# A change to a kernel

A Trainium2 kernel in raw Bass. Each change is traced through the code before it is run; then its result is given, and at the end why.

## The inputs

The reference program's inputs, by name, type and shape:

~~~text
x: float32 [32, 64, 1024]
itok_B_0_15: int32 [32]
itok_B_3_7: int32 [32]
L0_cond_weights: float32 [16, 64, 64]
L0_ffn_weight: float32 [1024, 1024]
L0_ffn_lora_A: float32 [8, 1024, 16]
L0_ffn_lora_B: float32 [8, 16, 1024]
L0_ffn_gw1: float32 [32, 1024]
L0_ffn_gb1: float32 [32]
L0_ffn_ln_gamma: float32 [32]
L0_ffn_ln_beta: float32 [32]
L0_ffn_gw2: float32 [8, 32]
L0_ffn_gb2: float32 [8]
L1_cond_weight: float32 [8, 1024, 1024]
L1_ffn_w_gate: float32 [2752, 1024]
L1_ffn_w_up: float32 [2752, 1024]
L1_ffn_w_down: float32 [1024, 2752]
~~~

## The kernel

This version passes the check below. Parts that the changes do not touch are left out, as marked.

~~~python
from contextlib import ExitStack
import concourse.bass as bass
from concourse import mybir
F32 = mybir.dt.float32
F16 = mybir.dt.float16
I8 = mybir.dt.int8
I32 = mybir.dt.int32
U8 = mybir.dt.uint8
I16 = mybir.dt.int16
ALU = mybir.AluOpType
ACT = mybir.ActivationFunctionType
X = mybir.AxisListType.X
ds = bass.ds
P = 128
NB, SEQ, D = 32, 64, 1024
NTOK = NB * SEQ
NT = NTOK // P
KC = D // P
H = D // 2
E, R, GH = 8, 16, 32
ER = E * R
CAPACITY = 3 * NTOK // E
NADP = 8
NSLOT = (NB + NADP) // 2
INNER = 2752
IC = (INNER + P - 1) // P
LAST = INNER - (IC - 1) * P
GRP = 512
HALF = GRP // 2
NP = IC // 2
NG = NTOK // GRP
TPG = GRP // P
READ_DUMMY, WRITE_DUMMY, SECOND_DUMMY = NB, NB + 2, NB + 3
ACT_COLS = (NB + 4) * SEQ
ACT_SCALE = 2.0 ** 4
WGT_SCALE = 2.0 ** 10
PROD = ACT_SCALE * WGT_SCALE
INTER_SCALE = 2.0 ** 4
ROUND = 1.5 * 2.0 ** 23 + 15360.0
BITS = 15360.0
LN_EPS = 1e-5
Q_EPS = 1e-5
QT = NT // 4
PIECE_G = 1280
NPIECE_G = -(-INNER * D // P // PIECE_G)
NMIX = 8
MIX_PAIR = (1, 0, 1, 0, 1, 0, 1, 0, 1, 2, 0, 1, 2, 0, 1, 2)
NGATE = 4
W0_PAIR = (3, 2, 3, 2, 3, 2, 0, 3)
FACTORS_AT = 6
NPIECE = 24
NBUF = 6
PIECE = -(-INNER * D // P * 2 // NPIECE)
F_PERM, F_POS, F_READ, F_WRITE, F_SECOND, F_RANK, F_ADP, F_CUM, F_USED, F_NEXT, F_COND = \
    0, 32, 64, 84, 104, 124, 144, 152, 160, 161, 181
NFIELD = 213
GATE_STEPS = ((1, 0, 0, True), (3, 3, 2, True), (4, 4, 1, True), (5, 5, 3, True),
              (2, 1, 0, False), (6, 2, 2, False), (0, 6, 3, False))
STEPS = ((1, 0, 0, True), (3, 3, 2, True), (4, 4, 1, True), (5, 5, 3, True),
         (0, 1, 0, False), (6, 2, 2, False), (2, 6, 3, False))
def build_program(nc, x, adapter_id, cond_id, cond_w, w0, lora_a, lora_b, gw1, gb1, ln_g, ln_b, gw2, gb2,
                  w1, w_gate, w_up, w_down, out):
    ctx = ExitStack()
    with ctx:
        def sb(name, shape, dt):
            return ctx.enter_context(nc.sbuf_tensor(name, shape, dt))
        def sem(name):
            return ctx.enter_context(nc.semaphore(name))
        w1s_dram = nc.dram_tensor("w1s_scratch", [NADP, KC, P, 2 * D], F16, kind="Internal").ap()
        x1_dram = nc.dram_tensor("x1_scratch", [NTOK, D], F32, kind="Internal").ap()
        wa_dram = nc.dram_tensor("wa_scratch", [NP, P, 2, 7 * H], F16, kind="Internal").ap()
        wb_dram = nc.dram_tensor("wb_scratch", [7, P, NP, H], F16, kind="Internal").ap()
        act_t = sb("act_t", [P, 2, KC, ACT_COLS], F16)
        region_q = sb("region_q", [P, 66 * 1024], U8)
        region_w = sb("region_w", [P, 80 * 1024], U8)
        def view(region, kb, dims, dt):
            n = 1
            for d in dims:
                n *= d
            at = int(kb * 1024)
            size = {F32: 4, I32: 4, F16: 2}[dt]
            v = region[:, at:at + n * size].bitcast(dt)
            names = "abcd"[:len(dims)]
            if len(dims) == 1:
                return v
            return v.rearrange(f"p ({' '.join(names)}) -> p {' '.join(names)}", **dict(zip(names, dims)))
# ... lines 87 to 89 left out
        x1_nat = [view(region_q, 40 + 4 * i, [D], F32) for i in range(2)]
        mix_nat = [view(region_q, kb, [D], F32) for kb in (32, 36, 48, 52, 16, 20, 24, 28)]
        gw1_nat = x1_nat[0]
        tmpw_t = view(region_q, 48, [2, NTOK], F16)
        lora_a_nat = view(region_q, 56, [P * R], F32)[0:E * KC]
        lora_spread = view(region_w, 40, [R * P], F32)[0:E * KC]
        lora_b_nat = x1_nat[1]
        lb = view(region_q, 60, [2, D], F16)
        w0_t = view(region_w, 0, [KC, 2, KC, P], F16)
        cond_bd = view(region_w, 32, [NT, P], F32)
        tmp = view(region_w, 40, [NT, ER + GH], F32)
        ag = view(region_w, 50, [2, KC, ER + GH], F16)
        gate_prod = view(region_w, 55, [QT, E, GH], F32)
        hid2 = view(region_w, 59, [NT, GH], F32)
        w1_t = region_w[:, 0:64 * 1024].bitcast(F16).rearrange("p (b s k o) -> p b s k o", b=2, s=2, k=KC)
        z_nat = [view(region_q, 58 + 4 * i, [D], F32) for i in range(2)]
        stat_in = [view(region_w, 64, [PIECE], F32), view(region_w, 72, [PIECE], F32), view(region_q, 32, [PIECE], F32),
                   view(region_q, 48, [PIECE], F32), view(region_q, 8, [PIECE], F32), view(region_q, 40, [PIECE], F32)]
        stat_gate = [view(region, kb, [PIECE_G], F32)
                     for region, kb in ((region_w, 64), (region_w, 69), (region_q, 48), (region_q, 53))]
        wq_gate = [view(region_q, 16, [D], F32), view(region_q, 0, [D], F32)]
        wq_up = [view(region_q, 20, [D], F32), view(region_q, 4, [D], F32)]
        wq_down = [view(region_q, 24, [D], F32), view(region_q, 44, [D], F32)]
        wd = view(region_q, 8, [8, H], F16)
        wa = [view(region_q, 28 + 8 * i, [8, H], F16) for i in range(2)]
        gate_s = [view(region_q, 48, [GRP], F32), view(region_w, 77, [GRP], F32)]
        st = [view(region_q, 50 + 8 * i, [8, HALF], F32) for i in range(2)]
        ring = [view(region_q, 14 * i, [2 * 7 * H], F16) for i in range(2)]
# ... lines 118 to 159 left out
        row = view(region_w, 76.0, [8, NT], F32)
# ... lines 161 to 163 left out
        pair = [ctx.enter_context(nc.psum_tensor(f"pair{i}", [P, D], F32)) for i in range(4)]
        def q_bank(ic, kind):
            return bank16((6, 7, 6 if isinstance(ic, int) and ic < 2 else 4)[kind])
        ix_ps = pair[0]
        def bank16(i):
            return pair[i // 2][:, (i % 2) * H:(i % 2 + 1) * H].bitcast(F16)
# ... lines 170 to 179 left out
        consts_ready = sem("consts_ready")
# ... lines 181 to 191 left out
        y_done = sem("y_done")
# ... lines 193 to 279 left out
        def loop(eng, start, end):
            return nc.Fori(start, end, engines=bass.OrderedEngineSet([eng.engine]), hint_back_edge=True)
        def wait_if(eng, sem, n):
            if not isinstance(n, int) or n > 0:
                eng.wait_ge(sem, n)
        def at(a, i):
            if isinstance(i, int):
                return a[:, i]
            names = "bcd"[:len(a.shape) - 2]
            return a[:, ds(i, 1)].rearrange(f"p x {' '.join(names)} -> p (x {names[0]}) {' '.join(names[1:])}")
        def chunked(a):
            return a.rearrange("p (k c) -> p k c", k=KC)
        def field(eng, at, i, hi, least=0):
            return eng.value_load(ixi[0:1, ds(at + i, 1)], min_val=least, max_val=hi)
        def fields(eng, at, n, hi):
            return nc.values_load_multi_w_load_instructions(ixi[0:1, ds(at, n)], engines=(eng.engine,), min_val=0,
                                                            max_val=hi)[1]
        wd_view = w_down.rearrange("(t p) i -> p t i", p=P)
        def load_q(eng, p, h, n, last=False):
            rows, cols = ((IC - 1) * P, LAST) if last else ((p + h * NP) * P, P)
            for kind, src in enumerate((w_gate, w_up)):
                if not isinstance(p, int) or n >= 2:
                    eng.wait_ge(q_turned[kind], n - 1)
                eng.dma_start((wq_gate, wq_up)[kind][h][0:cols, :], src[ds(rows, cols), :])\
                   .then_inc(wq_loaded[2 * kind + h], 16)
            if not isinstance(p, int) or n >= 2:
                eng.wait_ge(q_turned[2], n - 1)
            eng.dma_start(wq_down[h].rearrange("p (t i) -> p t i", t=KC)[:, :, 0:cols],
                          wd_view[:, :, ds((p + h * NP - 1) * P + P, cols)]).then_inc(wq_loaded[4 + h], 16)
        def store_wa(eng, p, h, n):
            eng.wait_ge(wa_ready, n + 1)
            eng.dma_start(wa_dram[ds(p, 1), :, h].rearrange("a p n -> (a p) n"),
                          wa[h][:, 1:8, :].rearrange("p a b -> p (a b)")).then_inc(wa_stored[h], 16)
        def store_wb(eng, p):
            eng.wait_ge(wb_ready, p + 1)
            eng.dma_start(wb_dram[:, :, ds(p, 1), :].rearrange("o p a d -> p o (a d)"), wd[:, 0:7, :])\
               .then_inc(wb_stored, 16)
        def bank(s, i):
            return pair[2 * s + i // 2][:, (i % 2) * H:(i % 2 + 1) * H]
        NPREP0 = KC
        INDEX_ALL = 8
        def gate_bank(t):
            return pair[(2, 2, 1)[t % 3]][:, (0, H, H)[t % 3]:(0, H, H)[t % 3] + ER + GH]
        def halves_at(a, p0, p1):
            return [a[:, :, ds(p * SEQ, SEQ)] for p in (p0, p1)]
        def piece_cols(p):
            return slice(p * PIECE_G, min((p + 1) * PIECE_G, INNER * D // P))
        FIRST_OPTIONAL = NSLOT - 3
        def piece_size(p):
            last = NPIECE // 2 - 1
            return PIECE if p % (last + 1) < last else INNER * D // P - last * PIECE
        def loads(t):
            return 16 * (t + 3)
        def stores(t):
            return 16 * t
        block = ctx.enter_context(nc.Block())
        @block.sync
        def _(sp):
            def load_w(rows, r, slot):
                if isinstance(r, int) and r < NPREP0:
                    wait_if(sp, w_transposed, r - 3)
                else:
                    sp.wait_ge(w_low, r - 3)
                sp.dma_start(w_nat[slot], rows).then_inc(w_loaded[slot], 16)
            def load_pair(dst, done, t):
                b0 = field(sp, F_PERM, 2 * t, NB - 1)
                b1 = field(sp, F_PERM, 2 * t + 1, NB - 1)
                sp.dma_start(dst[0:SEQ, :], x_rows[ds(b0 * SEQ, SEQ), :]).then_inc(done, 16)
                sp.dma_start(dst[SEQ:P, :], x_rows[ds(b1 * SEQ, SEQ), :]).then_inc(done, 16)
            def load_mix(t):
                wait_if(sp, y_done, t - NMIX + 1)
                sp.dma_start(mix_nat[t % NMIX], x_rows[t * P:(t + 1) * P, :]).then_inc(mix_loaded[t % NMIX], 16)
            def load_w0(r):
                load_w(w0[r * P:(r + 1) * P, :], r, r % 4)
            sp.dma_start(ixi[:, F_COND:F_COND + NB], cond_id.unsqueeze(0)).then_inc(cond_ids_loaded, 16)
            sp.dma_start(ids_row_i, adapter_id.partition_broadcast(NB)).then_inc(ids_loaded, 16)
            sp.dma_start(ids_col_i[:, 0:1], adapter_id.unsqueeze(1)).then_inc(ids_loaded, 16)
            for t in range(NT):
                if t < 6:
                    load_w0(t)
# ... lines 360 to 363 left out
                    sp.dma_start(lora_a_nat, lora_a.rearrange("e (k q) r -> (e k) (q r)", q=P)).then_inc(factors_loaded, 16)
                if t in (9, 11):
                    load_w0(6 + (t - 9) // 2)
            sp.dma_start(lora_b_nat, lora_b.rearrange("e r o -> (e r) o")).then_inc(factors_loaded, 16)
            sp.wait_ge(index_ready, INDEX_ALL)
            row_0 = field(sp, F_ADP, 0, NADP - 1) * D
            for o in range(4):
                load_w(w1_rows[ds(row_0 + o * P, P), :], NPREP0 + o, o)
            for t in range(2):
                sp.wait_ge(y_done, NT)
                load_pair(x_nat[t], x_loaded[t], t)
            for o in range(4, KC):
                load_w(w1_rows[ds(row_0 + o * P, P), :], NPREP0 + o, o - 4)
            def load_rank(r):
                if r == 0:
                    sp.wait_ge(tmpw_low, 2)
                    for s in range(4):
                        sp.wait_ge(w_stored[s], stores(2))
                sp.dma_start_transpose(w1_t[:, (r + 1) % 2].rearrange("p s k o -> p (s k) o"),
                                       w1s_dram[r].rearrange("o p n -> (o p) n")).then_inc(w1_loaded, 16)
            def layer0(i):
                for s in range(2):
                    t = 2 * i + s
                    sp.wait_ge(acc_released, t - 1)
                    load_pair(x_nat[s], x_loaded[s], t)
                    if isinstance(t, int) and t == 12:
                        load_rank(0)
                    used = field(sp, F_USED, 0, NADP)
                    row_i = field(sp, F_ADP, i, NADP - 1) * D
                    with sp.If(used > i):
                        for q in range(4):
                            load_w(w1_rows[ds(row_i + (4 * s + q) * P, P), :], NPREP0 + 4 * t + q, q)
# ... lines 396 to 440 left out
            def load_products(q, o):
                wait_if(sp, step_done, q - 1)
                sp.dma_start(ring_b[(q + 1) % 2], wb_dram[o]).then_inc(step_loaded[(q + 1) % 2], 16)
            def load_unit(q, u, s):
                sp.wait_ge(step_done, q - 1)
                sp.dma_start(ring[s], wa_dram[ds(u, 1)].rearrange("a p h n -> (a p) (h n)"))\
                  .then_inc(step_loaded[s], 16)
            def load_res(g):
                for tt in range(TPG):
                    if tt == 0:
                        sp.wait_ge(inter_low, NP * (g + 1))
                    wait_if(sp, out_stored[tt], 32 * g)
                    sp.dma_start(res[tt], x1_dram[(TPG * g + tt) * P:(TPG * g + tt + 1) * P, :])\
                      .then_inc(res_loaded[tt], 16)
            def store_out(g, tt, done, n):
                m = TPG * g + tt
                b0 = field(sp, F_PERM, 2 * m, NB - 1)
                b1 = field(sp, F_PERM, 2 * m + 1, NB - 1)
                sp.wait_ge(done, n)
                sp.dma_start(out_rows[ds(b0 * SEQ, SEQ), :], res[tt][0:SEQ, :]).then_inc(out_stored[tt], 16)
                sp.dma_start(out_rows[ds(b1 * SEQ, SEQ), :], res[tt][SEQ:P, :]).then_inc(out_stored[tt], 16)
            sp.wait_ge(wb_stored, 16 * NP)
            for kind in range(3):
# ... lines 464 to 495 left out
            for tt in range(TPG):
                sp.wait_ge(out_stored[tt], 32 * NG)
        @block.gpsimd
        def _(pool):
            pool.iota(iota_i[:, :], pattern=[[1, NB]], base=0, channel_multiplier=0).then_inc(consts_ready, 1)
            pool.iota(part_i[:, :], pattern=[[0, 1]], base=0, channel_multiplier=1).then_inc(consts_ready, 1)
            pool.memset(ones[:, :], 1.0).then_inc(consts_ready, 1)
            pool.memset(ident[:, :], 0.0).then_inc(consts_ready, 1)
            pool.memset(ident16[:, :], 0.0).then_inc(consts_ready, 1)
            pool.memset(cond_bd, 0.0).then_inc(consts_ready, 1)
            pool.wait_ge(consts_ready, 5)
            for m in (ident, ident16):
                pool.affine_select(out=m[:, :], in_=m[:, :], compare_op=ALU.not_equal, fill=1.0, base=0,
                                   pattern=[[-1, P]], channel_multiplier=1).then_inc(consts_ready, 1)
            def load_cond(i, c):
                cond = fields(pool, F_COND + 16 * i + 2 * c, 4, 15)
                for s in range(2):
                    wait_if(pool, cond_loaded[c + s], 32 * i if c > 0 else 0)
                    for h in range(2):
                        pool.dma_start(at(cond_bd[h * SEQ:(h + 1) * SEQ], 8 * i + c + s)[:, h * SEQ:(h + 1) * SEQ],
                                       cond_rows[ds(cond[2 * s + h] * SEQ, SEQ), :]).then_inc(cond_loaded[c + s], 16)
            pool.wait_ge(cond_ids_loaded, 16)
            pool.wait_ge(consts_ready, 8)
            for i in range(2):
                for c in range(2 - 2 * i, 8, 2):
                    load_cond(i, c)
            pool.memset(act_t[:, :, :, NTOK:ACT_COLS], 0.0).then_inc(consts_ready, 1)
            flat = [w.rearrange("a b -> (a b)").rearrange("(p n) -> p n", p=P) for w in (w_up, w_down)]
            def load_piece(p):
                n, at_p = piece_size(p), p % (NPIECE // 2) * PIECE
                wait_if(pool, stat_done, p - NBUF + 1)
                pool.dma_start(stat_in[p % NBUF][:, 0:n], flat[p // (NPIECE // 2)][:, at_p:at_p + n])\
                    .then_inc(stat_loaded[p % NBUF], 16)
# ... lines 529 to 547 left out
            def low_inter(g, u, s):
                pool.wait_ge(inter_high, g * NP + u + 1)
                pool.tensor_tensor(at(iop[:, 1], u), st[s][:, 0:7], at(iop[:, 0], u), ALU.subtract)\
                    .then_inc(inter_low, 1)
# ... lines 552 to 557 left out
        def _(pe):
            def transpose8(dst, src, idn):
                for k in range(KC):
                    mm = pe.transpose(dst[:, k * P:(k + 1) * P], src[:, k * P:(k + 1) * P], idn[:, :])
                return mm
            def prep(r, slot, loads, p, free):
                pe.wait_ge(w_loaded[slot], loads)
                if r == 6:
                    pe.wait_ge(y_low, 14)
                elif r == 7:
                    pe.wait_ge(ag_low, 2)
                else:
                    wait_if(pe, w_low, free)
                transpose8(pair[p], w_nat[slot], ident).then_inc(w_transposed, 1)
            def ix_sum(dst, lhs, rhs):
                return pe.matmul(dst, lhs, rhs, start=True, stop=True)
            def prep_w0(r):
                prep(r, r % 4, 16 * (r // 4 + 1), W0_PAIR[r], r - 1)
            def turn_factors():
                pe.wait_ge(w_low, 6)
                pe.wait_ge(factors_loaded, 32)
                for k in range(KC):
                    mm = pe.transpose(pair[2][:, k * GH:(k + 1) * GH], gw1_nat[0:GH, k * P:(k + 1) * P],
                                      ident[0:GH, 0:GH])
                mm.then_inc(factors_turned, 1)
                pe.wait_ge(lora_ready, 1)
                by_chunk = ident[0:E * KC, 0:E * KC].rearrange("p (e k) -> p k e", e=E)
                for r in range(R):
                    mm = pe.transpose(pair[3][:, r * E * KC:(r + 1) * E * KC], lora_spread[:, r * P:(r + 1) * P], by_chunk)
                mm.then_inc(factors_turned, 1)
            pe.wait_ge(consts_ready, 8)
            pe.wait_ge(index_sorted, 1)
            ix_sum(ix_ps[0:1, 0:NB], ix_part, ix_onehot)
            ix_sum(ix_ps[0:1, NB:2 * NB], ix_rank, ident[0:NB, 0:NB])
            ix_sum(ix_ps[0:NB, 64:96], ix_adp_b, ix_onehot)
            ix_sum(ix_ps[0:NB, 96:97], ix_onehot, ix_adp).then_inc(index_sum, 1)
            prep_w0(0)
            pe.wait_ge(index_sorted, 2)
            ix_sum(ix_ps[0:NB, 97:98], ix_lt, ix_start)
            ix_sum(ix_ps[0:NB, 98:99], ix_le, ix_new)
# ... lines 598 to 605 left out
            def mix(t):
                slot, s = t % NMIX, MIX_PAIR[t]
                pe.wait_ge(mix_loaded[slot], 16 * (t // NMIX + 1))
                pe.wait_ge(cond_first[t] if t < 2 else cond_loaded[t % 8], 32 * (t // 8 + 1 if t % 8 > 1 else 1))
                if s in MIX_PAIR[:t]:
                    pe.wait_ge(y_low, max(u for u in range(t) if MIX_PAIR[u] == s) + 1)
                elif s == 0:
                    pe.wait_ge(index_ready, INDEX_ALL)
                elif s == 2:
                    pe.wait_ge(ag_low, 1)
                for k in range(KC):
                    mm = pe.matmul(pair[s][:, k * P:(k + 1) * P], mix_nat[slot][:, k * P:(k + 1) * P],
                                   at(cond_bd, t), start=True, stop=True)
                mm.then_inc(y_done, 1)
            def gate(t):
                wait_if(pe, tmp_copied, t - 2)
                dst = gate_bank(t)
                n = 0
                for k in range(KC):
                    for a, b in ((0, 0), (0, 1), (1, 0)):
                        mm = pe.matmul(dst, act_t[:, a, k, ds(t * P, P)], ag[:, b, k, :],
                                       start=(n == 0), stop=(n == 3 * KC - 1))
                        n += 1
                mm.then_inc(tmp_done, 1)
            for t in range(NT):
                mix(t)
# ... lines 632 to 641 left out
            def main(t, s, q):
                if q == 0 and s < 3:
                    wait_if(pe, acc_released, t - 1)
                for k in (2 * q, 2 * q + 1):
                    for a, b in ((0, 0), (0, 1), (1, 0)):
                        for h in range(2):
                            pe.matmul(pair[s][:, h * H:(h + 1) * H], act_t[:, a, k, ds(t * P, P)],
                                      w0_t[:, 4 * h:4 * h + 4, b, k, :],
                                      start=(k == 0 and a + b == 0), stop=False)
            def lora(t, s):
                for a, b in ((0, 0), (0, 1), (1, 0)):
                    for h in range(2):
                        mm = pe.matmul(pair[s][:, h * H:(h + 1) * H], tmpw_t[:, a, ds(t * P, P)],
                                       lb[:, b, h * H:(h + 1) * H], start=False, stop=(a == 1))
                mm.then_inc(main_done, 1)
            def turn_x1(t, s):
                pe.wait_ge(acc_released, t + 1)
                wait_if(pe, x1_low, t)
                transpose8(pair[2], x1_nat[s], ident).then_inc(x1_transposed, 1)
# ... lines 661 to 668 left out
            pe.matmul(pair[2][:, 0:2 * E], ones[:, :], cnt[:, :, :].rearrange("p a b -> p (a b)"),
                      start=True, stop=True).then_inc(counted, 1)
            def turn_tmpw(half):
                for t in range(8 * half, 8 * half + 8):
                    mm = pe.transpose(pair[2][:, (t % 8) * P:(t % 8 + 1) * P],
                                      tmp[:, t, 0:ER], ident[:, :])
                mm.then_inc(tmpw_transposed, 1)
            for q in range(3):
                main(2, 3, q)
# ... lines 678 to 695 left out
            def layer0(i):
                for s in range(2):
                    t = 2 * i + s
                    main(t, s, 0)
                    turn_x1(t - 1, 1 - s)
                    for q in range(1, 4):
                        main(t, s, q)
                    lora(t, s)
            with loop(pe, 2, NT // 2) as i:
                layer0(i)
            def slot_fields(k):
                return field(pe, F_RANK, k, NADP - 1), field(pe, F_READ, k, NB * SEQ)
            def linear(k, s, fields=None):
                rank, at = fields or slot_fields(k)
                if isinstance(k, int) and k == 0:
                    pe.wait_ge(x1_low, 2)
                    pe.wait_ge(acc_released, NT - 1)
                pe.wait_ge(w1_loaded, rank * 16 + 16)
                wait_if(pe, z_copied_a, k - 1)
                wait_if(pe, z_copied_v, k - 1)
                buf = (rank + 1) % 2
                n = 0
                for c in range(KC):
                    for a, b in ((0, 0), (0, 1), (1, 0)):
                        for h in range(2):
                            mm = pe.matmul(pair[s][:, h * H:(h + 1) * H], act_t[:, a, c, ds(at, P)],
                                           w1_t[:, ds(buf, 1), b, c, h * H:(h + 1) * H].rearrange("p x o -> p (x o)"),
                                           start=(n == 0), stop=(n == 3 * KC - 1))
                        n += 1
                mm.then_inc(z_done, 1)
            def linear_t(k, s):
                pe.wait_ge(z_copied_a, k + 1)
                pe.wait_ge(z_copied_v, k + 1)
                pe.wait_ge(x1_low, NT) if isinstance(k, int) and k == 0 else wait_if(pe, z_low, k)
                transpose8(pair[2], z_nat[s], ident).then_inc(z_transposed, 1)
            pe.wait_ge(consts_ready, 9)
            def layer1(i):
                linear(2 * i + 1, 1)
                linear_t(2 * i, 0)
                linear(2 * i + 2, 0)
                linear_t(2 * i + 1, 1)
            linear(0, 0)
            turn_x1(NT - 1, 1)
            linear(1, 1)
            linear_t(0, 0)
# ... lines 741 to 745 left out
            def halves(a):
                return a.bitcast(F16).rearrange("p (k c two) -> p k c two", k=KC, two=2)[:, :, :, 0]
            def turn_q(n, h, p, kinds=(2, 0, 1)):
                for kind in kinds:
# ... lines 750 to 758 left out
                    for k in range(KC):
                        mm = pe.transpose(dst[:, k * P:(k + 1) * P], src[:, k], ident16[:, :])
                    mm.then_inc(q_turned[kind], 1)
            def gate_part(n, s, dst, first):
                pe.wait_ge(q_out[0], n + 1)
                pe.wait_ge(q_out[1], n + 1)
                wait_if(pe, prod_done, n - 1)
                for k in range(KC):
                    for a in range(2):
                        mm = pe.matmul(dst[:, s * H:(s + 1) * H],
                                       wa[s][:, first + k // 4, (k % 4) * P:(k % 4 + 1) * P],
                                       act_t[:, a, k, 0:GRP],
                                       start=(k == 0 and a == 0), stop=(k == KC - 1 and a == 1))
                return mm
            def gate_up(n, s):
                gate_part(n, s, pair[0], 2)
                gate_part(n, s, pair[1], 0).then_inc(gu_done, 1)
# ... lines 776 to 780 left out
            pe.wait_ge(stat_summed, 2)
            pe.matmul(pair[3][:, 0:3], ones[:, :], ssum[:, 0:3], start=True, stop=True).then_inc(mean_done, 1)
            linear_t(k - 4, 1)
            linear(k - 2, 1, fields)
# ... lines 785 to 803 left out
            def token_op(g, o, k):
                if o < 3:
                    at_g, quarter = g, (0, 2, 3)[o]
                else:
                    at_g, quarter = g - 1, o - 3
                c = at_g * GRP + quarter % 2 * HALF
                return [act_t[:, a, quarter // 2 * 4 + k, c:c + HALF] for a in range(2)]
            def unit(g, i, s):
# ... lines 812 to 819 left out
                for j in range(7):
# ... lines 821 to 827 left out
                    for h in (1, 0):
                        for k in range(KC // 2):
                            moving = token_op(g, o_b, k)
                            for a in range(2):
                                mm = pe.matmul(bank(s_bank, b)[:, (1 - h) * HALF:(2 - h) * HALF],
# ... lines 833 to 836 left out
                                               skip_group_check=True)
                    mm.then_inc(gs_done if j < 6 else step_done, 1)
            def down(g):
                for j in range(7):
# ... lines 841 to 844 left out
                    for part in ((range(0, NP - 1), range(NP - 1, NP)) if j == 0 else (range(NP),)):
                        for tp in range(2):
# ... lines 847 to 871 left out
                            if part[-1] == NP - 1:
                                mm.then_inc(dn_done if tp == 0 else step_done, 1)
            pe.wait_ge(z_low, NSLOT)
            turn_q(2, 0, 1)
# ... lines 876 to 894 left out
        def _(act):
            def high(dst, src, scale):
                return act.activation(dst, src, ACT.Copy, scale=scale)
            ps8 = [p[:, :].rearrange("p (k c) -> p k c", k=KC) for p in pair]
            def high_w0(r):
                act.wait_ge(w_transposed, r + 1)
                high(w0_t[:, r, 0], ps8[W0_PAIR[r]], WGT_SCALE).then_inc(w_high, 1)
            act.wait_ge(consts_ready, 3)
            act.activation(ssum[0:1, 3:4], ones[0:1, 0:1], ACT.Copy)
            act.wait_ge(cond_ids_loaded, 16)
            cond = fields(act, F_COND, 4, 15)
            act.wait_ge(consts_ready, 6)
            for t in range(2):
                for h in range(2):
                    act.dma_start(cond_bd[h * SEQ:(h + 1) * SEQ, t, h * SEQ:(h + 1) * SEQ],
                                  cond_rows[ds(cond[2 * t + h] * SEQ, SEQ), :]).then_inc(cond_first[t], 16)
            high_w0(0)
            high_w0(1)
            def y_part(t, p0, p1):
                act.wait_ge(y_done, t + 1)
                for h, dst in enumerate(halves_at(act_t[:, 0], p0, p1)):
                    ins = high(dst, ps8[MIX_PAIR[t]][:, :, h * SEQ:(h + 1) * SEQ], ACT_SCALE)
                ins.then_inc(y_high, 1)
            def tmp_part(t):
                act.wait_ge(tmp_done, t + 1)
                high(tmp[:, t], gate_bank(t), 1.0 / PROD).then_inc(tmp_copied, 1)
            def w_part(r1, slot, before, count):
                act.wait_ge(w_loaded[slot], count)
                wait_if(act, w_stored[slot], before)
                high(w_split[slot][:, 0], w_nat[slot], WGT_SCALE).then_inc(w_high, 1)
            def store_w(r1, slot):
                act.wait_ge(w_low, NPREP0 + r1 + 1)
                act.dma_start(w1s_rows[ds(r1, 1)].rearrange("a p n -> (a p) n"),
                              w_split[slot].rearrange("p s i -> p (s i)")).then_inc(w_stored[slot], 16)
            def gate_sqrt(quarter):
                act.wait_ge(var_ready, quarter + 1)
                part = slice(quarter * QT, (quarter + 1) * QT)
                act.activation(row[:, 2, part], row[:, 1, part], ACT.Sqrt).then_inc(gate_std, 1)
            gate_flat = w_gate.rearrange("a b -> (a b)").rearrange("(p n) -> p n", p=P)
            def load_gate(p):
                cols = piece_cols(p)
                wait_if(act, gate_summed, p - NGATE + 1)
                act.dma_start(stat_gate[p % NGATE][:, 0:cols.stop - cols.start], gate_flat[:, cols])\
                   .then_inc(gate_loaded[p % NGATE], 16)
            def sum_gate(p):
                cols = piece_cols(p)
                tile = stat_gate[p % NGATE][:, 0:cols.stop - cols.start]
                act.wait_ge(gate_loaded[p % NGATE], 16 * (p // NGATE) + 16)
                act.activation(tile, tile, ACT.Abs, accum_out=stat_g[:, p:p + 1]).then_inc(gate_summed, 1)
                if p + NGATE < NPIECE_G:
                    load_gate(p + NGATE)
# ... lines 946 to 972 left out
            def rank0_part(o):
                w_part(o, o % 4, stores(o // 4), loads(o // 4))
# ... lines 975 to 1012 left out
            act.wait_ge(factors_loaded, 48)
            high(lb[:, 0, :], lora_b_nat, WGT_SCALE).then_inc(ag_high, 1)
            sum_gate(5)
            sum_gate(6)
# ... lines 1017 to 1023 left out
            def prep_part(i, t):
                used = field(act, F_USED, 0, NADP)
                with act.If(used > i):
                    for q in range(4):
                        w_part(4 * t + q, q, stores(t), loads(t))
                        if q > 0:
                            store_w(4 * t + q - 1, q - 1)
                    store_w(4 * t + 3, 3)
            prep_part(1, 2)
            act.wait_ge(gate_summed, NPIECE_G)
            for i in range(2):
                act.wait_ge(tmpw_transposed, i + 1)
                high(tmpw_t[:, 0, i * D:(i + 1) * D], pair[2][:, :], 1.0).then_inc(tmpw_high, 1)
            def x1_part(t, s):
                act.wait_ge(x1_transposed, t + 1)
                high(act_t[:, 0, :, ds(t * P, P)], ps8[2], ACT_SCALE).then_inc(x1_high, 1)
                act.dma_start(x1_dram[ds(t * P, P), :], x1_nat[s]).then_inc(x1_stored[s], 16)
            for t in range(4):
# ... lines 1042 to 1047 left out
            def copy_z(k, s):
                act.wait_ge(z_done, k + 1)
                high(z_nat[s][:, 0:H], pair[s][:, 0:H], 1.0 / PROD).then_inc(z_copied_a, 1)
            def high_z(k):
                d0 = field(act, F_WRITE, k, WRITE_DUMMY * SEQ)
                d1 = field(act, F_SECOND, k, SECOND_DUMMY * SEQ)
                act.wait_ge(z_transposed, k + 1)
                high(act_t[:, 0, :, ds(d0, SEQ)], ps8[2][:, :, 0:SEQ], ACT_SCALE)
                high(act_t[:, 0, :, ds(d1, SEQ)], ps8[2][:, :, SEQ:P], ACT_SCALE).then_inc(z_high, 1)
            copy_z(0, 0)
            def layer1(i):
                copy_z(2 * i + 1, 1)
                high_z(2 * i)
                copy_z(2 * i + 2, 0)
                high_z(2 * i + 1)
# ... lines 1063 to 1074 left out
            def round_q(n, h, p):
                for kind in ((1, 2), (1, 2, 0))[h]:
                    act.wait_ge(clipped[kind], n + 1)
                    tile = (wq_gate[h], wq_up[h], wq_down[h])[kind]
                    act.activation(tile, tile, ACT.Copy, bias=ROUND, scale=inv[:, kind:kind + 1])\
                       .then_inc(rounded[kind] if kind else rounded_odd, 1)
            def store_q(n, h, p, kinds=(2, 0, 1)):
                for kind in kinds:
# ... lines 1083 to 1091 left out
                    else:
                        dst = wd[:, 0:8:7] if h == 0 else wd[:, 1:3]
                    act.activation(dst, src, ACT.Copy, bias=-BITS).then_inc(q_out[kind], 1)
            def evacuate(m, c, p):
                if c % 2 == 1:
                    store_q(m + 1, 0, p + 1, (0, 1))
                    if not isinstance(m, int) or 1 < m < IC - 2:
                        round_q(m + 2, 1, p + 1)
                    store_q(m + 1, 0, p + 1, (2,))
                else:
                    if not isinstance(m, int) or m < IC - 1:
                        store_q(m + 1, 1, p)
                    if not isinstance(m, int) or m < IC - 2:
                        round_q(m + 2, 0, p + 1)
            def scale_gate(n, s):
                act.wait_ge(gu_done, n + 1)
                wait_if(act, prod_done, n - 1)
                act.activation(gate_s[s], pair[0][:, s * H:(s + 1) * H], ACT.Copy, scale=inter_c[:, 0:1])                   .then_inc(gate_scaled, 1)
            def high_inter(g, u, s):
                act.wait_ge(st_ready, g * NP + u + 1)
                act.activation(at(iop[:, 0], u), st[s][:, 0:7], ACT.Copy).then_inc(inter_high, 1)
            def copy_p1(g, u, s):
                base = NP * (g - 1) + u
                act.wait_ge(gs_done, 6 * base + 1)
                wait_if(act, u2_done, base)
                act.activation(p1_s, bank((s + g) % 2, 0), ACT.Copy).then_inc(p1_copied, 1)
            def down(g):
                for tp in range(2):
                    if tp == 0:
                        act.wait_ge(dn_done, 7 * g + 1)
                    else:
                        act.wait_ge(step_done, 18 * g + 1)
                    if g == 0 and tp == 0:
                        for h in range(2):
                            act.wait_ge(wa_stored[h], 16 * NP)
                    if g > 0:
                        act.wait_ge(inter1_done, NP * g)
                    act.activation(dp1[tp], bank((NP + g + tp) % 2, 0), ACT.Copy).then_inc(dp1_copied, 1)
            def high_t(g, k):
                act.wait_ge(t_ready, 4 * g + k + 1)
                act.activation(act_t[:, 0, k::4, g * GRP:(g + 1) * GRP],
                               t32[:, :, :].rearrange("p (q a) c -> p q (a c)", q=2), ACT.Copy).then_inc(t_high, 1)
# ... lines 1134 to 1199 left out
        def _(v):
            ps8 = [p[:, :].rearrange("p (k c) -> p k c", k=KC) for p in pair]
            def low(dst, src, scale, hi):
                return v.scalar_tensor_tensor(out=dst, in0=src, scalar=scale, in1=hi,
                                              op0=ALU.mult, op1=ALU.subtract)
            step = [0]
            def then(instruction):
                step[0] += 1
                instruction.then_inc(index_step, 1)
                v.wait_ge(index_step, step[0])
            def compare(dst, row, column, op, scale=None):
                if scale is None:
                    return v.tensor_scalar(dst, row, column, None, op)
                return v.tensor_scalar(dst, row, column, scale, op, ALU.mult)
            nums = iota[0:NB, :]
            v.wait_ge(consts_ready, 2)
            then(v.tensor_copy(iota[:, :], iota_i[:, :]))
            then(v.tensor_copy(ix_part, part_i[0:NB, :]))
# ... lines 1218 to 1267 left out
            def low_w0(r):
                v.wait_ge(w_high, r + 1)
                low(w0_t[:, r, 1], ps8[W0_PAIR[r]], WGT_SCALE, w0_t[:, r, 0]).then_inc(w_low, 1)
            low_w0(0)
            low_w0(1)
            def low_y(t, p0, p1):
                v.wait_ge(y_high, t + 1)
                hi, lo = halves_at(act_t[:, 0], p0, p1), halves_at(act_t[:, 1], p0, p1)
                for h in range(2):
                    ins = low(lo[h], ps8[MIX_PAIR[t]][:, :, h * SEQ:(h + 1) * SEQ], ACT_SCALE, hi[h])
                ins.then_inc(y_low, 1)
            def low_w(r1, slot):
                v.wait_ge(w_high, NPREP0 + r1 + 1)
                low(w_split[slot][:, 1], w_nat[slot], WGT_SCALE, w_split[slot][:, 0]).then_inc(w_low, 1)
            count = [0]
            def gthen(instruction):
                count[0] += 1
                instruction.then_inc(gate_step, 1)
                v.wait_ge(gate_step, count[0])
            def per_channel(a, n=NT):
                return a.unsqueeze(1).broadcast_to([P, n, a.shape[1]])
            def per_token(a, n):
                return a.unsqueeze(2).broadcast_to([P, NT, n])
            def per_tile(a, n):
                return a.unsqueeze(2).broadcast_to([P, QT, n])
# ... lines 1293 to 1296 left out
            def gate_moments(quarter):
                part = slice(quarter * QT, (quarter + 1) * QT)
                hq, tot, sq = hid[:, part, :], total[:, part], hid2[:, part, :]
                v.wait_ge(tmp_copied, (quarter + 1) * QT)
                gthen(v.tensor_tensor(hq, tmp[:, part, ER:ER + GH], per_channel(g1b[:, :], QT), ALU.add))
                gthen(v.tensor_reduce(tot, hq, X, ALU.add))
                gthen(v.scalar_tensor_tensor(out=hq, in0=per_tile(tot, GH), scalar=-1.0 / GH, in1=hq,
                                             op0=ALU.mult, op1=ALU.add))
                gthen(v.tensor_tensor(sq, hq, hq, ALU.mult))
                gthen(v.tensor_reduce(var[:, part], sq, X, ALU.add))
                v.tensor_scalar(var[:, part], var[:, part], 1.0 / GH, LN_EPS, ALU.mult, ALU.add).then_inc(var_ready, 1)
# ... lines 1308 to 1326 left out
            for t0 in range(0, NT, 4):
                pos = fields(v, F_POS + 2 * t0, 8, NB - 1)
                for t in range(t0, t0 + 4):
# ... lines 1330 to 1332 left out
                    if t == FACTORS_AT:
# ... lines 1334 to 1338 left out
                        for e in range(E):
                            cols = slice(e * R, (e + 1) * R)
                            ins = low(ag[:, 1, :, cols], placed[:, e], WGT_SCALE, ag[:, 0, :, cols])
                        ins.then_inc(ag_low, 1)
            low_w0(6)
            low_w0(7)
# ... lines 1345 to 1358 left out
            v.wait_ge(ag_high, 3)
            low(lb[:, 1, :], lora_b_nat, WGT_SCALE, lb[:, 0, :]).then_inc(ag_low, 1)
            gate_logits(3)
            gthen(v.tensor_tensor(gt, gt, per_channel(g2b[:, :]), ALU.add))
            def choose(top, one):
                gthen(v.tensor_reduce(top, gt, X, ALU.max))
                gthen(v.tensor_tensor(is_top, gt, per_token(top, E), ALU.is_equal))
                gthen(v.scalar_tensor_tensor(out=gl, in0=is_top, scalar=-float(E), in1=per_channel(iota[:, 0:E]),
                                             op0=ALU.mult, op1=ALU.add))
                gthen(v.tensor_reduce(total, gl, X, ALU.min))
                gthen(v.tensor_tensor(one, gl, per_token(total, E), ALU.is_equal))
# ... lines 1370 to 1387 left out
            for e in range(E):
                ins = v.tensor_tensor(tmp[:, :, e * R:(e + 1) * R], tmp[:, :, e * R:(e + 1) * R],
                                      wgt[:, :, e].unsqueeze(2).broadcast_to([P, NT, R]), ALU.mult)
            ins.then_inc(tmpw_ready, 1)
            def prep_low(i, t):
                used = field(v, F_USED, 0, NADP)
                with v.If(used > i):
                    for q in range(4):
                        low_w(4 * t + q, q)
# ... lines 1397 to 1401 left out
            def residual(t, s, acc):
                v.wait_ge(main_done, t + 1)
                v.wait_ge(x_loaded[s], 32 * (t // 2 + 2) if isinstance(t, int) else 16 * t + 64 - 16 * s)
                wait_if(v, x1_stored[s], 8 * (t - s))
                v.scalar_tensor_tensor(out=x1_nat[s], in0=acc[:, :], scalar=1.0 / PROD, in1=x_nat[s],
                                       op0=ALU.mult, op1=ALU.add).then_inc(acc_released, 1)
            def low_x1(t):
                v.wait_ge(x1_high, t + 1)
                low(act_t[:, 1, :, ds(t * P, P)], ps8[2], ACT_SCALE, act_t[:, 0, :, ds(t * P, P)])\
                    .then_inc(x1_low, 1)
# ... lines 1412 to 1427 left out
            def copy_z(k, s):
                v.wait_ge(z_done, k + 1)
                v.tensor_scalar(z_nat[s][:, H:D], pair[s][:, H:D], 1.0 / PROD, None, ALU.mult).then_inc(z_copied_v, 1)
            def low_z(k, last=False):
                d0 = field(v, F_WRITE, k, WRITE_DUMMY * SEQ)
                d1 = field(v, F_SECOND, k, SECOND_DUMMY * SEQ)
                v.wait_ge(z_high, k + 1)
                low(act_t[:, 1, :, ds(d0, SEQ)], ps8[2][:, :, 0:SEQ], ACT_SCALE, act_t[:, 0, :, ds(d0, SEQ)])
                low(act_t[:, 1, :, ds(d1, SEQ)], ps8[2][:, :, SEQ:P], ACT_SCALE, act_t[:, 0, :, ds(d1, SEQ)])\
                    .then_inc(z_low, 1)
            def sum_piece(p):
                v.wait_ge(stat_loaded[p % NBUF], 16 * (p // NBUF) + 16)
                v.tensor_reduce(stat[:, p:p + 1], stat_in[p % NBUF][:, 0:piece_size(p)], X, ALU.add,
                                apply_absolute_value=True).then_inc(stat_done, 1)
            copy_z(0, 0)
            for j in range(NPIECE // 2):
# ... lines 1444 to 1448 left out
            def quantize(n, h, p, last=False):
                for kind in range(3):
                    tile = (wq_gate[h], wq_up[h], wq_down[h])[kind]
                    if last:
                        v.wait_ge(zeroed, kind + 1)
                    v.wait_ge(wq_loaded[2 * kind + h], 16 * p + 16)
                    v.tensor_scalar(tile, tile, clip[:, kind:kind + 1], nclip[:, kind:kind + 1], ALU.min, ALU.max)                     .then_inc(clipped[kind], 1)
                if h == 0:
                    v.wait_ge(clipped[0], n + 1)
                    v.tensor_scalar(wq_gate[h], wq_gate[h], inv[:, 0:1], ROUND, ALU.mult, ALU.add)\
                     .then_inc(rounded[0], 1)
            def turn_b(p):
                v.wait_ge(q_out[2], 2 * p + 2)
                v.tensor_tensor(wd[:, 3], wd[:, 7], wd[:, 0], ALU.subtract).then_inc(wb_step, 1)
                v.tensor_tensor(wd[:, 5], wd[:, 2], wd[:, 7], ALU.subtract).then_inc(wb_step, 1)
                v.wait_ge(wb_step, 3 * p + 2)
                v.tensor_tensor(wd[:, 4], wd[:, 5], wd[:, 0], ALU.add).then_inc(wb_step, 1)
                v.wait_ge(wb_step, 3 * p + 3)
                v.tensor_tensor(wd[:, 6], wd[:, 1], wd[:, 4], ALU.subtract).then_inc(wb_ready, 1)
            def low_inter(u, s):
                v.wait_ge(inter_high, u + 1)
                v.tensor_tensor(at(iop[:, 1], u), st[s][:, 0:7], at(iop[:, 0], u), ALU.subtract).then_inc(inter_low, 1)
            def turn_a(n, h):
                t = wa[h]
                v.wait_ge(q_out[0], n + 1)
                v.wait_ge(q_out[1], n + 1)
                v.tensor_tensor(t[:, 4], t[:, 0], t[:, 1], ALU.add).then_inc(wa_step, 1)
                v.tensor_tensor(t[:, 6], t[:, 2], t[:, 0], ALU.subtract).then_inc(wa_step, 1)
                v.wait_ge(wa_step, 3 * n + 2)
                v.tensor_tensor(t[:, 5], t[:, 4], t[:, 2], ALU.subtract).then_inc(wa_step, 1)
                v.wait_ge(wa_step, 3 * n + 3)
                v.tensor_tensor(t[:, 7], t[:, 3], t[:, 5], ALU.subtract).then_inc(wa_ready, 1)
            def inter_sums(s, steps):
                t = st[s]
                v.tensor_tensor(t[:, 3], t[:, 7], t[:, 2], ALU.add).then_inc(st_step, 1)
                v.tensor_tensor(t[:, 5], t[:, 1], t[:, 7], ALU.subtract).then_inc(st_step, 1)
                v.wait_ge(st_step, steps + 2)
                v.tensor_tensor(t[:, 4], t[:, 3], t[:, 1], ALU.subtract).then_inc(st_step, 1)
                v.wait_ge(st_step, steps + 3)
                v.tensor_tensor(t[:, 6], t[:, 0], t[:, 4], ALU.subtract).then_inc(st_ready, 1)
            def product(n, h, p, s):
                v.wait_ge(gate_scaled, n + 1)
                if h == 0:
                    wait_if(v, inter_low, p - 1)
                dst = st[s][:, 1:8:6] if h == 0 else st[s][:, 0:3:2]
                v.tensor_tensor(dst, pair[1][:, h * H:(h + 1) * H].rearrange("p (a b) -> p a b", a=2),
                                gate_s[h].rearrange("p (a b) -> p a b", a=2), ALU.mult).then_inc(prod_done, 1)
                if h == 1:
                    v.wait_ge(prod_done, n + 1)
                    inter_sums(s, 3 * p)
# ... lines 1499 to 1549 left out
            def down(g):
                def wait_product(j, tp):
                    if tp == 0:
                        v.wait_ge(dn_done, 7 * g + j + 1)
                    else:
                        v.wait_ge(step_done, 18 * g + j + 1)
                def onto(dst, src):
                    return v.scalar_tensor_tensor(out=dst, in0=src, scalar=out_c[:, 0:1], in1=dst,
                                                  op0=ALU.mult, op1=ALU.add)
# ... lines 1559 to 1678 left out
_INS = ['x', 'itok_B_3_7', 'itok_B_0_15', 'L0_cond_weights', 'L0_ffn_weight', 'L0_ffn_lora_A', 'L0_ffn_lora_B',
        'L0_ffn_gw1', 'L0_ffn_gb1', 'L0_ffn_ln_gamma', 'L0_ffn_ln_beta', 'L0_ffn_gw2', 'L0_ffn_gb2',
        'L1_cond_weight', 'L1_ffn_w_gate', 'L1_ffn_w_up', 'L1_ffn_w_down']
def kernel(**inputs):
# ... lines 1683 to 1688 left out
    for name in _INS:
        a = _np.ascontiguousarray(inputs[name])
        arrays[f"in_{name}"] = a
        args.append(nc.dram_tensor(f"in_{name}", a.shape, _mybir.dt.from_np(a.dtype), kind="ExternalInput").ap())
    args.append(nc.dram_tensor("out", (NB, SEQ, D), F32, kind="ExternalOutput").ap())
# ... lines 1694 to 1697 left out
~~~

## The check

Each version is built for the chip and then run in the instruction-level simulator with its race detector on. The run must end, and the outputs must be finite and agree with the reference within bounds. A version can fail by a data race, a semaphore race, a deadlock, NaN or inf, wrong values, a read of memory that it has not written, or a refusal by the build. The simulator fills memory that was never written with NaN and refuses most reads of bytes that still belong to an earlier tile.

## Change 1, to the kernel above

~~~diff
--- before.py
+++ after.py
@@ -96,7 +96,7 @@
         lora_b_nat = x1_nat[1]
         lb = view(region_q, 60, [2, D], F16)
         w0_t = view(region_w, 0, [KC, 2, KC, P], F16)
-        cond_bd = view(region_w, 32, [NT, P], F32)
+        cond_w_t = view(region_w, 32, [NT, SEQ], F32)
         tmp = view(region_w, 40, [NT, ER + GH], F32)
         ag = view(region_w, 50, [2, KC, ER + GH], F16)
         gate_prod = view(region_w, 55, [QT, E, GH], F32)
@@ -320,6 +320,8 @@
         INDEX_ALL = 8
         def gate_bank(t):
             return pair[(2, 2, 1)[t % 3]][:, (0, H, H)[t % 3]:(0, H, H)[t % 3] + ER + GH]
+        def mix_half(t, h):
+            return pair[MIX_PAIR[t]][:, h * H:(h + 1) * H].rearrange("p (k c) -> p k c", k=KC)
         def halves_at(a, p0, p1):
             return [a[:, :, ds(p * SEQ, SEQ)] for p in (p0, p1)]
         def piece_cols(p):
@@ -347,7 +349,7 @@
                 sp.dma_start(dst[0:SEQ, :], x_rows[ds(b0 * SEQ, SEQ), :]).then_inc(done, 16)
                 sp.dma_start(dst[SEQ:P, :], x_rows[ds(b1 * SEQ, SEQ), :]).then_inc(done, 16)
             def load_mix(t):
-                wait_if(sp, y_done, t - NMIX + 1)
+                wait_if(sp, y_done, 2 * (t - NMIX + 1))
                 sp.dma_start(mix_nat[t % NMIX], x_rows[t * P:(t + 1) * P, :]).then_inc(mix_loaded[t % NMIX], 16)
             def load_w0(r):
                 load_w(w0[r * P:(r + 1) * P, :], r, r % 4)
@@ -370,7 +372,7 @@
             for o in range(4):
                 load_w(w1_rows[ds(row_0 + o * P, P), :], NPREP0 + o, o)
             for t in range(2):
-                sp.wait_ge(y_done, NT)
+                sp.wait_ge(y_done, 2 * NT)
                 load_pair(x_nat[t], x_loaded[t], t)
             for o in range(4, KC):
                 load_w(w1_rows[ds(row_0 + o * P, P), :], NPREP0 + o, o - 4)
@@ -502,7 +504,6 @@
             pool.memset(ones[:, :], 1.0).then_inc(consts_ready, 1)
             pool.memset(ident[:, :], 0.0).then_inc(consts_ready, 1)
             pool.memset(ident16[:, :], 0.0).then_inc(consts_ready, 1)
-            pool.memset(cond_bd, 0.0).then_inc(consts_ready, 1)
             pool.wait_ge(consts_ready, 5)
             for m in (ident, ident16):
                 pool.affine_select(out=m[:, :], in_=m[:, :], compare_op=ALU.not_equal, fill=1.0, base=0,
@@ -512,10 +513,10 @@
                 for s in range(2):
                     wait_if(pool, cond_loaded[c + s], 32 * i if c > 0 else 0)
                     for h in range(2):
-                        pool.dma_start(at(cond_bd[h * SEQ:(h + 1) * SEQ], 8 * i + c + s)[:, h * SEQ:(h + 1) * SEQ],
+                        pool.dma_start(cond_w_t[h * SEQ:(h + 1) * SEQ, 8 * i + c + s],
                                        cond_rows[ds(cond[2 * s + h] * SEQ, SEQ), :]).then_inc(cond_loaded[c + s], 16)
             pool.wait_ge(cond_ids_loaded, 16)
-            pool.wait_ge(consts_ready, 8)
+            pool.wait_ge(consts_ready, 7)
             for i in range(2):
                 for c in range(2 - 2 * i, 8, 2):
                     load_cond(i, c)
@@ -585,7 +586,7 @@
                 for r in range(R):
                     mm = pe.transpose(pair[3][:, r * E * KC:(r + 1) * E * KC], lora_spread[:, r * P:(r + 1) * P], by_chunk)
                 mm.then_inc(factors_turned, 1)
-            pe.wait_ge(consts_ready, 8)
+            pe.wait_ge(consts_ready, 7)
             pe.wait_ge(index_sorted, 1)
             ix_sum(ix_ps[0:1, 0:NB], ix_part, ix_onehot)
             ix_sum(ix_ps[0:1, NB:2 * NB], ix_rank, ident[0:NB, 0:NB])
@@ -614,9 +615,13 @@
                 elif s == 2:
                     pe.wait_ge(ag_low, 1)
                 for k in range(KC):
-                    mm = pe.matmul(pair[s][:, k * P:(k + 1) * P], mix_nat[slot][:, k * P:(k + 1) * P],
-                                   at(cond_bd, t), start=True, stop=True)
-                mm.then_inc(y_done, 1)
+                    for h in range(2):
+                        rows = slice(h * SEQ, (h + 1) * SEQ)
+                        mm = pe.matmul(pair[s][:, h * H + k * SEQ:h * H + (k + 1) * SEQ],
+                                       mix_nat[slot][rows, k * P:(k + 1) * P],
+                                       cond_w_t[rows, t, :], start=True, stop=True)
+                        if k == KC - 1:
+                            mm.then_inc(y_done, 1)
             def gate(t):
                 wait_if(pe, tmp_copied, t - 2)
                 dst = gate_bank(t)
@@ -728,7 +733,7 @@
                 pe.wait_ge(z_copied_v, k + 1)
                 pe.wait_ge(x1_low, NT) if isinstance(k, int) and k == 0 else wait_if(pe, z_low, k)
                 transpose8(pair[2], z_nat[s], ident).then_inc(z_transposed, 1)
-            pe.wait_ge(consts_ready, 9)
+            pe.wait_ge(consts_ready, 8)
             def layer1(i):
                 linear(2 * i + 1, 1)
                 linear_t(2 * i, 0)
@@ -903,17 +908,16 @@
             act.activation(ssum[0:1, 3:4], ones[0:1, 0:1], ACT.Copy)
             act.wait_ge(cond_ids_loaded, 16)
             cond = fields(act, F_COND, 4, 15)
-            act.wait_ge(consts_ready, 6)
             for t in range(2):
                 for h in range(2):
-                    act.dma_start(cond_bd[h * SEQ:(h + 1) * SEQ, t, h * SEQ:(h + 1) * SEQ],
+                    act.dma_start(cond_w_t[h * SEQ:(h + 1) * SEQ, t],
                                   cond_rows[ds(cond[2 * t + h] * SEQ, SEQ), :]).then_inc(cond_first[t], 16)
             high_w0(0)
             high_w0(1)
             def y_part(t, p0, p1):
-                act.wait_ge(y_done, t + 1)
+                act.wait_ge(y_done, 2 * t + 2)
                 for h, dst in enumerate(halves_at(act_t[:, 0], p0, p1)):
-                    ins = high(dst, ps8[MIX_PAIR[t]][:, :, h * SEQ:(h + 1) * SEQ], ACT_SCALE)
+                    ins = high(dst, mix_half(t, h), ACT_SCALE)
                 ins.then_inc(y_high, 1)
             def tmp_part(t):
                 act.wait_ge(tmp_done, t + 1)
@@ -1274,7 +1278,7 @@
                 v.wait_ge(y_high, t + 1)
                 hi, lo = halves_at(act_t[:, 0], p0, p1), halves_at(act_t[:, 1], p0, p1)
                 for h in range(2):
-                    ins = low(lo[h], ps8[MIX_PAIR[t]][:, :, h * SEQ:(h + 1) * SEQ], ACT_SCALE, hi[h])
+                    ins = low(lo[h], mix_half(t, h), ACT_SCALE, hi[h])
                 ins.then_inc(y_low, 1)
             def low_w(r1, slot):
                 v.wait_ge(w_high, NPREP0 + r1 + 1)
~~~

### Trace

1. Hunks in order.
   - `cond_bd` (region_w, 32 KiB, `[NT, P]` F32) becomes `cond_w_t`, `[NT, SEQ]` F32, at the same offset.
   - New helper `mix_half(t, h)`: a `[128, 8, 64]` view of one bank of `pair[MIX_PAIR[t]]`.
   - `load_mix` waits for `y_done` at `2 * (t - NMIX + 1)`. The x load before layer 0 waits for `2 * NT`.
   - Pool loses the memset of `cond_bd` and its `consts_ready` increment.
   - `load_cond` writes `cond_w_t`. Pool and PE waits on `consts_ready` go from 8 to 7, and the PE's later one from 9 to 8.
   - `mix` issues two 64-row matmuls per k, one per bank, with two `y_done` increments per t.
   - Act loses `act.wait_ge(consts_ready, 6)`, its first DMAs target `cond_w_t`, and `y_part` waits for `2 * t + 2`.
   - `y_part` and `low_y` read through `mix_half`.

2. Space and overlap. `cond_w_t` takes 16*64*4 = 4096 bytes, 32..36 KiB of region_w. The old buffer took 8 KiB, 32..40. `w0_t` is 8*2*8*128*2 = 32 KiB and ends at 32; `lora_spread` and `tmp` start at 40. The new range lies inside the old one, so no new neighbour is touched.

3. Count of `consts_ready`. Pool increments are two iotas and three memsets (ones, ident, ident16), giving 5. Then come two affine_selects, 7, and the act_t memset, 8.
   - `pool.wait_ge(consts_ready, 5)` now needs every one of the five, so both identities are zeroed before affine_select reads them.
   - Wait 7 on PE covers both finished identities. Wait 8 before layer 1 covers the act_t padding.
   - Act's wait for 3 and Vector's for 2 concern the first iotas and `ones`, whose positions are unchanged.
   
   The printed waits all fit. Any use in omitted lines cannot be judged.

4. What went with the removed block? The memset zeroed the off-diagonal halves, and the act wait for 6 kept the first DMAs behind it. Is a zero still needed? The new matmul reads `cond_w_t[rows, t, :]` with rows 0:64 or 64:128, all 64 columns. For t = 0 and 1, act's DMAs fill both halves: `cond_w_t[h * SEQ:(h + 1) * SEQ, t]`, a `[64, 64]` target against a `[64, 64]` source. For t = 2..7 pool writes with i = 0, c = 2, 4, 6. For t = 8..15 it writes with i = 1, c = 0..6. So all 16 slots are written in both halves, with no unwritten byte left to read. The removed wait guarded only the memset's write, and no other printed writer of those bytes precedes the DMAs. The `cond` registers are still read after `cond_ids_loaded` 16.

5. Does PE wait for those bytes? Unchanged line: `cond_first[t] if t < 2 else cond_loaded[t % 8], 32 * (...)`. At t = 0, cond_first[0] reaches 32 after two DMAs of 16. At t = 8, `cond_loaded[0]` is first incremented by the i = 1 load, so 32 is right. At t = 10, `cond_loaded[2]` needs 64, and pool waits for 32 before its second pair there, so two loads do not share the count in flight. Both halves have landed in each case.

6. Arithmetic of the mix. Old: column `k*128 + h*64 + c` held the sum over rows of half h, since the other half was zero. New: `pair[s][:, h * H + k * SEQ : ...]` holds the sum over the 64 rows of half h, at 512h + 64k + c. For k = 7, h = 1 the columns are 960..1024, the end of the pair. `mix_half(t, h)` cuts 512h..512h+512 and splits it as k = 8, c = 64, so element (k, c) is exactly that column. The destination `act_t[:, 0][:, :, ds(p*64, 64)]` is `[128, 8, 64]`, which agrees. Vector reads the same view with the `hi` made from it.

7. Legality of the matmul. Stationary `mix_nat[slot][rows, k*128:(k+1)*128]` is 64 partitions by 128 columns. Moving is 64 partitions by 64 columns. Both start at partition 0 or both at 64, which the Trainium skill's tensor-engine page names among the legal row positions. Output is 128 partitions from 0, 64 fp32 columns inside one bank.

8. Row tiles 0 and 64 now alternate. Do two of them hit one bank together? The skill's PSUM page says different row tiles must not access one bank at the same time. h = 0 writes only bank 2s, h = 1 only bank 2s+1, so within one mix each tile keeps to its own bank. A reuse of the pair waits for `y_low`: at t = 2, pair 1 waits for y_low 1; at t = 15, pair 2 waits for y_low 13 (last use t = 12). First uses: pair 1 at t = 0 has no earlier printed writer (W0_PAIR names 3, 2 and 0); pair 0 waits for `index_ready`; pair 2 waits for `ag_low`. The full-array transposes of r = 6 into pair 0 wait for y_low 14, and the last mix there is t = 13. The start flag clears bits of the bank, but every output is a single overwriting matmul, so nothing is lost.

9. Is `y_done` sound with two increments? Each tile's last matmul (k = 7) increments: h = 0, then h = 1, making 2t+2 after mix t. Could an h = 0 increment of t+1 stand in for h = 1 of t? The tensor-engine page states that matmuls complete in program order, tiles included, so value 2t+2 means both tiles of t are done.
   - `y_part(0)` waits for 2 and `y_part(15)` for 32.
   - `load_mix(8)` waits for 2 and refills slot 0 after mix 0. `load_mix(15)` waits for 16, mixes 0..7.
   - The x loads wait for 32, all mixes.
   
   A stale `t + 1` or `NT` form does not remain among the printed uses.

10. Deadlock question. Mix 8 needs `mix_loaded[0]` at 32, which needs y_done 2 from mix 0, issued earlier on PE. Mix 2 needs y_low 1, from act and Vector after y_done 2. No new wait points forward, and the removed act wait only frees that queue.

11. Weighing. Buffer, counts, shapes and banks all agree, and the zeros the old form needed are no longer read. The riskiest new access is the pair of row tiles running side by side into one pair of banks; the column base `h * H + k * SEQ` closes it by giving each tile its own bank. What remains is an unseen line still using an old count, or a detector stricter about the order of row tiles. The forecast is a pass.

Verdict before the run: it passes the check (chance of passing: 83 in 100).

### Result

The version passed the check. It also gave the right result on a Trainium2 chip.

## Why change 1 passed

A near version failed with a data race:

~~~text
PsumBankConflict: PSUM bank conflict (core 0): PE WRITE(pair1) and the earlier PE WRITE(pair1) both use PSUM bank 2, partitions 0-31, and nothing orders them: the earlier instruction is PE instruction #31 and engine PE is only synchronized with PE instructions through #16. PSUM collision: two Tensor Engine matmuls from different row tiles (stationary operands at SBUF partitions 0 and 64, tiling mode 64x128) write the same PSUM bank quadrant (partitions 0-127 and 0-127) without ordering. The PE array runs different row tiles of one tiling mode concurrently; on trn2 this is NRT error 1004 (PSUM_COLLISION) at 4 or more fp32 columns per matmul and silently wrong sums at 1-2 columns.
[cut]
~~~

From that version to this one (the hunks that bear on the fault; 8 others are left out):

~~~diff
--- before.py
+++ after.py
@@ -321,4 +321,6 @@
         def gate_bank(t):
             return pair[(2, 2, 1)[t % 3]][:, (0, H, H)[t % 3]:(0, H, H)[t % 3] + ER + GH]
+        def mix_half(t, h):
+            return pair[MIX_PAIR[t]][:, h * H:(h + 1) * H].rearrange("p (k c) -> p k c", k=KC)
         def halves_at(a, p0, p1):
             return [a[:, :, ds(p * SEQ, SEQ)] for p in (p0, p1)]
@@ -617,8 +618,9 @@
                     for h in range(2):
                         rows = slice(h * SEQ, (h + 1) * SEQ)
-                        mm = pe.matmul(pair[s][:, k * P + h * SEQ:k * P + (h + 1) * SEQ],
+                        mm = pe.matmul(pair[s][:, h * H + k * SEQ:h * H + (k + 1) * SEQ],
                                        mix_nat[slot][rows, k * P:(k + 1) * P],
-                                       cond_bd[rows, t, rows], start=True, stop=True)
-                mm.then_inc(y_done, 1)
+                                       cond_w_t[rows, t, :], start=True, stop=True)
+                        if k == KC - 1:
+                            mm.then_inc(y_done, 1)
             def gate(t):
                 wait_if(pe, tmp_copied, t - 2)
@@ -1278,5 +1279,5 @@
                 hi, lo = halves_at(act_t[:, 0], p0, p1), halves_at(act_t[:, 1], p0, p1)
                 for h in range(2):
-                    ins = low(lo[h], ps8[MIX_PAIR[t]][:, :, h * SEQ:(h + 1) * SEQ], ACT_SCALE, hi[h])
+                    ins = low(lo[h], mix_half(t, h), ACT_SCALE, hi[h])
                 ins.then_inc(y_low, 1)
             def low_w(r1, slot):
~~~

The place most easily broken is `mix`, where the matmuls alternate between stationary rows 0:64 and 64:128, that is, between two row tiles. The skill's PSUM page says different row tiles must not write one bank at the same time, and the message states the same rule.

The near version wrote `pair[s][:, k * P + h * SEQ:k * P + (h + 1) * SEQ]`. For k = 0 both halves fall in columns 0..127, one 512-column bank. With pair1 that bank is bank 2, which the message names, for row tiles at partitions 0 and 64, with nothing ordering the two writes. The message numbers only the earlier instruction, #31; that the later one is the k = 0, h = 1 matmul of the first mix is likely.

The passing line writes `h * H + k * SEQ`. With H = 512, half 0 covers columns 0..511 and half 1 covers 512..1023, so each row tile keeps its own bank in a mix. `mix_half` reads the same columns, and the increment under `if k == KC - 1` counts each tile's last matmul, so `2 * t + 2` covers both. Reuse of a pair waits on `y_low`, which follows both.

The trace in hindsight. The forecast was right. Step 8 decided it: "h = 0 writes only bank 2s, h = 1 only bank 2s+1", which is the very line separating this version from the near one. Steps 6 and 9 support it: columns 960..1024 for the last block recount correctly, and counts 2 and 32 match sixteen mixes of two increments. Steps 3 to 5 also recount: 5, 7 and 8 for `consts_ready`, and 32 for `cond_loaded[0]`. The pass settles the two doubts left in step 11, a stale count in a left-out line and a stricter detector, as far as the simulator sees; the chip run also gave the right result.

To carry over. When a matmul is split into row tiles starting at partitions 0 and 64 that write the same output partitions, check that the output columns of the two tiles fall in different PSUM banks, or that a wait or an explicit drain orders the two writes, and that the last matmul is counted before the result is read.
